# Graph network: neighbour means, edge network, weighted sum and three propagation hops

A Trainium2 kernel in Tile, and a series of changes to it. Each change is traced through the code, then its result is given.

Edges come in groups of up to 128, eight groups to a chunk, and `static_windows` gives each group the few 128-node blocks that its destinations may fall in. For each group `gather_pass` takes messages, in most passes source rows fetched by indirect DMA, VectorE builds a one-hot of the destinations, and TensorE adds one-hot times message into a PSUM tile per block, which `done` consumes after the block's last group. From block `dmin` on, `adjacency` also builds dense blocks in `t_adj`, and `hybrid_pass` uses these for all edges after the first 480 groups. The edge network makes one loop over chunks to collect batch statistics and a second one to apply them and sum. Dependencies between tiles order the engines, and `general` recomputes everything under `tc.If(bad > 0)` when a window check has failed.

## The inputs

The reference program's inputs, by name, type and shape:

~~~text
x: float32 [12500, 64]
src: int32 [212500]
dst: int32 [212500]
edge_attr_64: float32 [212500, 64]
edge_weight1: float32 [212500, 1]
L0_gnn_conv1_Wl: float32 [64, 64]
L0_gnn_conv1_bl: float32 [64]
L0_gnn_conv1_Wr: float32 [64, 64]
L0_gnn_mlp_W1: float32 [64, 64]
L0_gnn_mlp_b1: float32 [64]
L0_gnn_mlp_W2: float32 [64, 64]
L0_gnn_mlp_b2: float32 [64]
L0_gnn_conv2_Wl: float32 [64, 64]
L0_gnn_conv2_bl: float32 [64]
L0_gnn_conv2_Wr: float32 [64, 64]
L1_gnn_u: float32 [16, 64]
L1_gnn_W1: float32 [128, 64]
L1_gnn_b1: float32 [64]
L1_gnn_g1: float32 [64]
L1_gnn_be1: float32 [64]
L1_gnn_W2: float32 [128, 64]
L1_gnn_b2: float32 [64]
L1_gnn_g2: float32 [64]
L1_gnn_be2: float32 [64]
L2_gnn_weight: float32 [64, 64]
L2_gnn_h_bias: float32 [64]
L3_gnn_W: float32 [64, 64]
L3_gnn_b: float32 [64]
~~~

## The kernel

This version passes the check below. Parts that the changes do not touch are left out, as marked.

~~~python
from contextlib import ExitStack
import concourse.bass as bass
import concourse.tile as tile
from concourse import mybir
from concourse._compat import with_exitstack
from concourse.masks import make_identity
F32 = mybir.dt.float32
I32 = mybir.dt.int32
BF16 = mybir.dt.bfloat16
F16 = mybir.dt.float16
AF = mybir.ActivationFunctionType
ALU = mybir.AluOpType
AX = mybir.AxisListType
ET = mybir.EngineType
PSUM = bass.MemoryType.PSUM
P = 128
F = 64
T3 = 3 * F
D = 4
G0 = 480
BIG = 4.0e6
J = 8
CH = P * J
W = 128
EPS = 1e-5
MARGIN = 64
# ... lines 27 to 29 left out
IN_RANGE = "a node index, a flag, or the number of windows between two node indices"
def edge_groups(n_edges):
    out, e = [], 0
    while e < n_edges or len(out) % J:
        n = min(2 * P, n_edges - e)
        assert n % 2 == 0
        out += [(e, n // 2), (e + n // 2, n // 2)]
        e += n
    return out
def static_windows(n_nodes, n_edges):
    last = -(-n_nodes // P) * P - 1
    out = []
    for e, n in edge_groups(n_edges):
        lo = e * n_nodes // n_edges - MARGIN
        hi = (e + n) * n_nodes // n_edges + MARGIN
        lo, hi = min(max(lo, 0), last), min(max(hi, 0), last)
        if n < P:
            hi = last
        out.append((lo // P, hi // P - lo // P + 1))
    return out
class Net:
    def __init__(self, tc, aps, n_edges):
        self.tc, self.nc = tc, tc.nc
        self.x, self.src, self.dst, self.att, self.ea, self.wts, self.wbd, self.cols, self.rows, self.wins, self.edst, self.esrc, self.out = aps
        self.E = n_edges
        self.N = self.x.shape[0]
        self.NB = -(-self.N // P)
        self.NP = self.NB * P
        self.NG = self.src.shape[1]
        self.NCH = self.NG // J
        self.full = self.N // P
        self.tail = self.N - self.full * P
    def constants(self, const):
        nc = self.nc
        NG = self.NG
        self.srci = const.tile([P, NG], I32, name="srci")
        nc.sync.dma_start(self.srci, self.src)
        self.wt = const.tile([F, 11, F], F32, name="wt")
        nc.sync.dma_start(self.wt, self.wts)
        self.wb = const.tile([P, P], F32, name="wb")
        nc.scalar.dma_start(self.wb, self.wbd)
        self.col = const.tile([P, 8], F32, name="col")
        nc.sync.dma_start(self.col, self.cols)
        self.row = const.tile([P, 4, F], F32, name="row")
        nc.scalar.dma_start(self.row, self.rows)
        self.ident = const.tile([P, P], F32, name="ident")
        make_identity(nc, self.ident)
        self.i64 = self.ident[0:F, 0:F]
        self.identb = const.tile([P, P], BF16, name="identb")
        nc.vector.tensor_copy(self.identb, self.ident)
        self.bad = const.tile([P, 4], F32, name="bad")
        nc.vector.memset(self.bad, 0.0)
        iota_i = const.tile([P, 4 * P], I32, name="iota_i")
        nc.gpsimd.iota(iota_i, pattern=[[1, 4 * P]], base=0, channel_multiplier=0)
        self.iota = const.tile([P, 3 * P], F32, name="iota")
        nc.vector.tensor_copy(self.iota, iota_i[:, 0 : 3 * P])
        self.ramp = {}
        for n in (2, 3):
            w = -(-n * P // 6) * 2
            ramp = const.tile([P, 3, w + 2], F16, name=f"ramp{n}")
# ... lines 90 to 92 left out
        self.line = const.tile([P, 4 * P], F16, name="line")
        nc.vector.tensor_copy(self.line, iota_i)
        self.drel = const.tile([P, NG], F32, name="drel")
        self.epst = const.tile([P, 1], F32, name="epst")
        nc.vector.memset(self.epst, EPS)
        self.w1 = const.tile([P, F], F32, name="w1")
        self.w2 = const.tile([P, F], F32, name="w2")
# ... lines 100 to 102 left out
        self.wlr2 = const.tile([F, 2 * F], F32, name="wlr2")
        nc.vector.tensor_copy(self.wlr2, self.wt[:, WL2 : WR2 + 1, :].rearrange("p a f -> p (a f)"))
    def check_windows(self, prep):
        nc = self.nc
        NG = self.NG
        dsti = prep.tile([P, NG], I32, name="dsti")
        nc.scalar.dma_start(dsti, self.dst)
        wn = prep.tile([P, 2, NG], F32, name="wn")
# ... lines 111 to 113 left out
        over = prep.tile([P, NG], F32, name="over")
        nc.vector.tensor_tensor(over, self.drel, wn[:, 1, :], ALU.is_ge)
        under = prep.tile([P, NG], F32, name="under")
# ... lines 117 to 119 left out
    def verdict(self, pool, psum):
        nc = self.nc
        part = pool.tile([P, 1], F32, name="part")
        nc.vector.tensor_reduce(part, self.bad, AX.X, ALU.max)
        pt = psum.tile([1, P], F32, name="pt")
        nc.tensor.transpose(pt[0:1, :], part, self.ident)
        worst = pool.tile([1, 1], F32, name="worst")
        nc.vector.tensor_reduce(worst, pt[0:1, :], AX.X, ALU.max)
        badi = pool.tile([1, 1], I32, name="badi")
# ... lines 129 to 132 left out
    def row_bias(self, r, nb):
        return self.row[:, r, :][:, None, :].to_broadcast([P, nb, F])
    def affine(self, scale, bias, mean, var, gamma, beta):
        nc = self.nc
        nc.scalar.activation(scale, var, AF.Sqrt, bias=self.epst[0 : scale.shape[0], :])
        nc.vector.reciprocal(scale, scale)
        nc.vector.tensor_tensor(scale, scale, gamma, ALU.mult)
        nc.vector.tensor_tensor(bias, mean, scale, ALU.mult)
        nc.vector.tensor_tensor(bias, beta, bias, ALU.subtract)
    def edge_bn(self, pool, stats, n_stats):
        nc = self.nc
        col = self.col
        mv = pool.tile([P, 2], F32, name="mvh")
        nc.vector.bn_aggr(mv, stats[:, 0:n_stats, :].rearrange("p a b -> p (a b)"))
        mo = pool.tile([P, 2], F32, name="mo")
        nc.sync.dma_start(mo[0:F, :], mv[F:P, :])
        nc.scalar.dma_start(mo[F:P, :], mv[0:F, :])
        half = pool.tile([P, 3], F32, name="half")
# ... lines 151 to 155 left out
        sb = pool.tile([P, 2], F32, name="sb")
        self.affine(sb[:, 0:1], sb[:, 1:2], half[:, 0:1], half[:, 1:2], col[:, G1 : G1 + 1], col[:, BE1 : BE1 + 1])
        return sb
    def tail_stats(self, stats, n_stats, h):
        for q in range(J // 2):
            n = edge_groups(self.E)[(self.NCH - 1) * J + 2 * q][1]
            if n:
                self.nc.vector.bn_stats(stats[:, n_stats, :], h[:, q * P : q * P + n])
                n_stats += 1
        return n_stats
def together(main, n_main, side, n_side, start=0):
    made = 0
    for i, _ in enumerate(main):
        want = n_side * max(0, i + 1 - start) // max(1, n_main - start)
        while made < want and next(side, None) is None:
            made += 1
    for _ in side:
        pass
@with_exitstack
def fast(ctx: ExitStack, net: Net):
    tc, nc = net.tc, net.nc
    N, NB, NP, NG, NCH, E = net.N, net.NB, net.NP, net.NG, net.NCH, net.E
    wt, col, ident, i64, row = net.wt, net.col, net.ident, net.i64, net.row
    wins = static_windows(N, E)
    bmax = max(b0 + n - 1 for b0, n in wins[:G0])
    dmin = min(b0 for b0, _ in wins[G0:])
    HB = NB // 2
    assert NB % 2 == 0 and G0 % J == 0 and dmin <= bmax + 1
    keep = ctx.enter_context(tc.tile_pool(name="keep", bufs=1))
    psum = ctx.enter_context(tc.tile_pool(name="psum", bufs=1, space=PSUM))
    dram = ctx.enter_context(tc.tile_pool(name="dram", bufs=1, space=bass.MemoryType.DRAM))
    node = ctx.enter_context(tc.tile_pool(name="node", bufs=3))
    X = keep.tile([P, NB, F], F32, name="X")
# ... lines 189 to 193 left out
    rdeg = keep.tile([P, NB], F32, name="rdeg")
    dinv = keep.tile([P, NB], F32, name="dinv")
    dinv2 = keep.tile([P, NB], F32, name="dinv2")
    t_adj = dram.tile([NB - dmin, P, NB * P], BF16, name="t_adj")
    def split(parts, t, rest):
        hi, mid, lo = parts
        nc.scalar.copy(hi, t)
        nc.vector.tensor_tensor(rest, t, hi, ALU.subtract)
        nc.scalar.copy(mid, rest)
        nc.vector.tensor_tensor(lo, rest, mid, ALU.subtract)
    def thirds(t):
        return [t[..., i * F : (i + 1) * F] for i in range(3)]
    def gather_pass(work, n_groups, message, done, m=T3, close=None, closed=()):
        first, last = {}, {}
        for g, (b0, n) in enumerate(wins[:n_groups]):
            for b in range(b0, b0 + n):
                first.setdefault(b, g)
                last[b] = g
        ps = {}
        msg = None
        for g, (b0, n) in enumerate(wins[:n_groups]):
            c, j = divmod(g, J)
            if j == 0:
                msg = message(c)
            oh = work.tile([P, 3 * P + 6], BF16, name="oh", bufs=8)
            ramp = net.ramp[max(n, 2)]
            nc.vector.tensor_scalar(
                oh[:, 0 : 3 * ramp.shape[2]], ramp, net.drel[:, g : g + 1], None, ALU.is_equal
            )
            for b in range(b0, b0 + n):
                if first[b] == g:
                    ps[b] = psum.tile([P, T3 + 1], F32, name="ps", tag="agg", bufs=3)
                nc.tensor.matmul(
                    ps[b][:, 0:m], oh[:, (b - b0) * P : (b - b0 + 1) * P], msg[:, j, 0:m],
                    start=first[b] == g, stop=last[b] == g and b not in closed,
                )
            for b in range(b0, b0 + n):
                if last[b] == g:
                    if b in closed:
                        close(b, ps[b], False)
                    done(b, ps.pop(b))
            if j == J - 1:
                yield
    def hybrid_pass(work, adj, t, xs, done, loops):
        def close(b, ps, start):
            left = (NB if b >= dmin else 0) + (1 if loops else 0)
            for h in range(2 if b >= dmin else 0):
                at = adj.tile([P, HB, P], BF16, name="at")
                nc.sync.dma_start(
                    at, t_adj[b - dmin, :, h * HB * P : (h + 1) * HB * P].rearrange("p (s d) -> p s d", d=P)
                )
                for s in range(HB):
                    left -= 1
                    nc.tensor.matmul(ps[:, 0:T3], at[:, s, :], xs[:, h * HB + s, :], start=start, stop=left == 0)
                    start = False
            if loops:
                nc.tensor.matmul(ps[:, 0:T3], net.identb, xs[:, b, :], start=start, stop=True)
        def dense():
            for b in range(bmax + 1, NB):
                ps = psum.tile([P, T3], F32, name="pd", tag="blk", bufs=2)
                close(b, ps, True)
                done(b, ps)
                yield
        closed = range(0 if loops else dmin, NB)
        sums = gather_pass(work, G0, gathered(work, t), done, close=close, closed=closed)
        together(sums, G0 // J, dense(), NB - 1 - bmax)
    def summed(ps):
        r = node.tile([P, F], F32, name="sum3")
        nc.vector.tensor_reduce(r, ps[:, 0:T3].rearrange("p (t f) -> p f t", t=3), AX.X, ALU.add)
        return r
    def rows_of(table, out, g):
        nc.gpsimd.indirect_dma_start(
            out=out,
            out_offset=None,
            in_=table,
            in_offset=bass.IndirectOffsetOnAxis(ap=net.srci[:, g : g + 1], axis=0),
        )
    def gathered(work, table, m=T3, dtype=BF16):
        def message(c):
            msg = work.tile([P, J, m], dtype, name="msg", tag=f"msg{m}", bufs=4)
            for j in range(J):
                rows_of(table, msg[:, j, :], c * J + j)
            return msg
        return message
    def split_messages(work, t):
        msg = work.tile([P, J, T3], BF16, name="parts", bufs=4)
        rest = work.tile([P, J, F], F32, name="rest", bufs=2)
        split(thirds(msg), t, rest)
        return msg
    def table(name, m=T3, dtype=BF16):
        return dram.tile([NP, m], dtype, name=name)
    def to_table(t, xs, b, r):
        rest = node.tile([P, F], F32, name="nrest")
        split(thirds(xs[:, b, :]), r, rest)
        nc.sync.dma_start(t[b * P : (b + 1) * P, :], xs[:, b, :])
    def layernorm(b):
        st = node.tile([P, 6], F32, name="st")
        mv = node.tile([P, 2], F32, name="mv")
        nc.vector.bn_stats(st, X[:, b, :])
        nc.vector.bn_aggr(mv, st)
        sd = node.tile([P, 1], F32, name="sd")
        nc.scalar.activation(sd, mv[:, 1:2], AF.Sqrt, bias=net.epst)
        nc.vector.reciprocal(sd, sd)
        shift = node.tile([P, 1], F32, name="shift")
        nc.vector.scalar_tensor_tensor(shift, mv[:, 0:1], -1.0, sd, ALU.mult, ALU.mult)
        nc.scalar.activation(X[:, b, :], X[:, b, :], AF.Identity, bias=shift, scale=sd)
    def transposed(t):
        m = t.shape[1]
        pt = psum.tile([P, P], F32, name="pxt", tag="a")
        nc.tensor.transpose(pt[0:m, :], t, ident)
        xt = node.tile([P, P], F32, name="xt")
        nc.scalar.copy(xt[0:m, :], pt[0:m, :])
        return xt[0:m, :]
    def times(b, weight):
        xt = transposed(X[:, b, :])
        pr = psum.tile([P, F], F32, name="pr", tag="c", bufs=2)
        nc.tensor.matmul(pr, xt, weight, start=True, stop=True)
        return pr
    def mean_and_own(b, ps):
        cat = node.tile([P, 2 * F], F32, name="cat")
        nc.scalar.activation(cat[:, 0:F], summed(ps), AF.Copy, scale=rdeg[:, b : b + 1])
        nc.scalar.copy(cat[:, F : 2 * F], X[:, b, :])
        return transposed(cat)
    LQ = 125
    LC = E // LQ
    RW = N // LQ // D
    assert LQ * LC == E and LQ * RW * D == N
    KEYS = NB * D
    W0 = dmin * P // D
    n_win = N // D
    def adjacency(kl):
        key = kl.tile([P, n_win], F32, name="key")
        low = kl.tile([P, n_win], F16, name="low")
        t_keys = dram.tile([2 * E + 2 * P], F32, name="t_keys")
        starts = kl.tile([P, RW], I32, name="starts")
        with tc.tile_pool(name="prep", bufs=1) as prep:
            d = prep.tile([LQ, LC + 1], I32, name="d")
            nc.scalar.dma_start(d, bass.AP(tensor=net.edst.tensor, offset=net.edst.offset, ap=[[LC, LQ], [1, LC + 1]]))
            s = prep.tile([LQ, LC], I32, name="s")
            nc.scalar.dma_start(s, net.esrc.rearrange("(q c) -> q c", c=LC))
            df = prep.tile([LQ, LC + 1], F32, name="df")
            nc.vector.tensor_copy(df, d)
            base = prep.tile([LQ, 1], I32, name="base")
            nc.gpsimd.iota(base, pattern=[[0, 1]], base=RW * D, channel_multiplier=-RW * D)
            basef = prep.tile([LQ, 1], F32, name="basef")
            nc.vector.tensor_copy(basef, base)
            rel = prep.tile([LQ, LC], F16, name="rel")
            nc.vector.tensor_scalar(rel, df[:, 0:LC], basef, None, ALU.add)
            yield
            tmp = prep.tile([LQ, LC], I32, name="tmp")
# ... lines 344 to 346 left out
            less = prep.tile([LQ, 3 * RW + 1], F32, name="less")
            junk = prep.tile([LQ, LC], F16, name="junk")
# ... lines 349 to 354 left out
            off = prep.tile([LQ, 1], F32, name="off")
            nc.vector.tensor_scalar(off, less[:, 3 * RW : 3 * RW + 1], float(LC), None, ALU.is_lt)
            nc.vector.tensor_tensor(net.bad[0:LQ, 2:3], less[:, 0:1], off, ALU.max)
            shifts = prep.tile([P, P + 2], F32, name="shifts")
            nc.vector.memset(shifts, 0.0)
            nc.vector.tensor_copy(shifts[:, 1 : P + 1], ident)
            pst = psum.tile([P, RW + 1], F32, name="pst", tag="a")
            for i in range(3):
                at = (2 - i) * RW
                nc.tensor.matmul(
                    pst[0:LQ, :], shifts[0:LQ, i : i + LQ], less[:, at : at + RW + 1], start=i == 0, stop=i == 2
                )
            before = prep.tile([LQ, 1], I32, name="before")
            nc.gpsimd.iota(before, pattern=[[0, 1]], base=-LC, channel_multiplier=LC)
            beforef = prep.tile([LQ, 1], F32, name="beforef")
            nc.vector.tensor_copy(beforef, before)
            nc.vector.tensor_single_scalar(beforef, beforef, 0.0, ALU.max)
            st = prep.tile([LQ, RW + 1], F32, name="sts")
            nc.vector.tensor_scalar(st, pst[0:LQ, :], beforef, float(E), ALU.add, ALU.min)
            held = prep.tile([LQ, RW], F32, name="held")
            nc.vector.tensor_tensor(held, st[:, 1 : RW + 1], st[:, 0:RW], ALU.subtract)
            nc.vector.tensor_single_scalar(held, held, float(P), ALU.is_gt)
            nc.vector.tensor_reduce(net.bad[0:LQ, 3:4], held, AX.X, ALU.max)
            nc.vector.tensor_single_scalar(starts[0:LQ, :], st[:, 0:RW], 2.0, ALU.mult)
            yield
            kf = prep.tile([LQ, LC], F32, name="kf")
            pairs = prep.tile([LQ, LC, 2], F32, name="pairs")
            nc.vector.tensor_single_scalar(tmp, d[:, 0:LC], D.bit_length() - 1, ALU.arith_shift_right)
            nc.vector.tensor_single_scalar(kf, tmp, float(KEYS), ALU.mult)
            nc.vector.tensor_single_scalar(tmp, d[:, 0:LC], D - 1, ALU.bitwise_and)
            nc.vector.tensor_tensor(kf, kf, tmp, ALU.add)
            yield
            nc.vector.tensor_single_scalar(tmp, s, P.bit_length() - 1, ALU.arith_shift_right)
            nc.vector.scalar_tensor_tensor(kf, tmp, float(D), kf, ALU.mult, ALU.add)
            nc.vector.tensor_single_scalar(tmp, s, P - 1, ALU.bitwise_and)
            nc.vector.tensor_copy(pairs[:, :, 1], tmp)
            yield
            nc.gpsimd.iota(tmp, pattern=[[1, LC]], base=0, channel_multiplier=LC)
            nc.vector.tensor_scalar(df[:, 0:LC], tmp, float(G0 * P), BIG, ALU.is_lt, ALU.mult)
            nc.vector.tensor_tensor(pairs[:, :, 0], kf, df[:, 0:LC], ALU.add)
            nc.scalar.dma_start(t_keys[0 : 2 * E].rearrange("(q c) -> q c", c=2 * LC), pairs.rearrange("q c t -> q (c t)"))
            none = prep.tile([1, 2 * P], F32, name="none")
            nc.vector.memset(none, 0.0)
            nc.vector.memset(none.rearrange("a (p t) -> a p t", t=2)[:, :, 0], BIG)
            nc.scalar.dma_start(t_keys[2 * E : 2 * E + 2 * P].rearrange("(a c) -> a c", a=1), none)
            yield
        with tc.tile_pool(name="rows", bufs=1) as rows:
            first = rows.tile([LQ, RW], I32, name="first")
            nc.gpsimd.iota(first, pattern=[[KEYS, RW]], base=0, channel_multiplier=KEYS * RW)
            firstf = rows.tile([LQ, RW], F32, name="firstf")
            nc.vector.tensor_copy(firstf, first)
            edges = rows.tile([LQ, RW, P, 2], F32, name="edges")
            for r in range(RW):
                nc.gpsimd.indirect_dma_start(
                    out=edges[:, r, :, :].rearrange("q c t -> q (c t)"),
                    out_offset=None,
                    in_=t_keys.rearrange("(a b) -> a b", b=1),
                    in_offset=bass.IndirectOffsetOnAxis(ap=starts[0:LQ, r : r + 1], axis=0),
# ... lines 413 to 415 left out
            for r in range(RW):
                here = edges[:, r, :, 0]
                nc.vector.tensor_scalar(here, here, firstf[:, r : r + 1], None, ALU.subtract)
                pe = psum.tile([P, 2, P], F32, name="ped", tag="a")
                for i in range(2):
                    nc.tensor.transpose(pe[:, i, 0:LQ], edges[:, r, :, i], ident[0:LQ, 0:LQ])
                nc.scalar.copy(key.rearrange("p (q r) -> p q r", r=RW)[:, :, r], pe[:, 0, 0:LQ])
                nc.scalar.copy(low.rearrange("p (q r) -> p q r", r=RW)[:, :, r], pe[:, 1, 0:LQ])
                if r % 5 == 4:
                    yield
        yield "ready"
        with tc.tile_pool(name="build", bufs=1) as build:
            for b in range(dmin, NB):
                w0, w1 = b * P // D, min((b + 1) * P // D, n_win)
                a = build.tile([P, NB, P], BF16, name="a", bufs=2)
                if w1 < (b + 1) * P // D:
                    nc.vector.memset(a[:, :, (w1 - w0) * D : P], 0.0)
                for w in range(w0, w1):
                    i = (w - w0) % J
                    if i == 0:
                        n = min(J, w1 - w)
                        lows = build.tile([P, J, P], BF16, name="lows", bufs=3)
# ... lines 438 to 443 left out
                    keys = build.tile([P, KEYS], BF16, name="keys", bufs=4)
                    nc.vector.tensor_scalar(keys, net.line[:, 0:KEYS], key[:, w : w + 1], None, ALU.is_equal)
                    pb = psum.tile([P, KEYS], F32, name="pb", tag="blk", bufs=2)
# ... lines 447 to 454 left out
    def conv1(b, ps):
# ... lines 456 to 459 left out
        for weight, bias, func in ((net.w1, BL1, AF.Relu), (wt[:, M1, :], BM1, AF.Relu), (wt[:, M2, :], BM2, AF.Identity)):
            p1 = psum.tile([F, P], F32, name="p1", tag="c", bufs=2)
            nc.tensor.matmul(p1, weight, h, start=True, stop=True)
            h = node.tile([F, P], F32, name="h1")
            nc.scalar.activation(h, p1, func, bias=col[0:F, bias : bias + 1])
        pr = psum.tile([P, 2 * F], F32, name="pr2", tag="c", bufs=2)
# ... lines 466 to 471 left out
    with tc.tile_pool(name="xs0", bufs=1) as xp:
        xs = xp.tile([P, NB, T3], BF16, name="xs")
        with tc.tile_pool(name="work0", bufs=1) as work, tc.tile_pool(name="kl", bufs=1) as kl:
            with tc.tile_pool(name="wins", bufs=1) as prep:
                net.check_windows(prep)
                XC = J
                for b0 in range(0, NB, XC):
                    nb = min(XC, NB - b0)
                    parts = prep.tile([P, XC, T3 + 2], BF16, name="xparts", bufs=2)
                    rest = prep.tile([P, XC, F], F32, name="xrest", bufs=2)
                    split(thirds(parts[:, 0:nb, :]), X[:, b0 : b0 + nb, :], rest[:, 0:nb, :])
                    nc.vector.memset(parts[:, 0:nb, T3 : T3 + 2], 1.0)
                    nc.sync.dma_start(t_x[b0 * P : (b0 + nb) * P, :].rearrange("(b p) f -> p b f", p=P), parts[:, 0:nb, :])
            made = adjacency(kl)
            sums = gather_pass(work, NG, gathered(work, t_x, T3 + 2), conv1, m=T3 + 1)
            ahead = 0
            for step in made:
                if step == "ready":
                    break
                if next(sums, 0) is None:
                    ahead += 1
            together(sums, NCH - ahead, made, n_build)
        nc.scalar.activation(dinv, dinv2, AF.Sqrt)
        nc.vector.reciprocal(dinv, dinv)
        nc.vector.reciprocal(dinv2, dinv2)
        t_y = table("t_y", F, F32)
        def conv2(b, ps):
            nc.vector.scalar_tensor_tensor(X[:, b, :], summed(ps), rdeg[:, b : b + 1], X[:, b, :], ALU.mult, ALU.add)
            layernorm(b)
            pr = times(b, wt[:, W1A, :])
            yr = node.tile([P, F], F32, name="yr")
            nc.vector.tensor_tensor(yr, pr, row[:, R1, :], ALU.add)
            nc.sync.dma_start(t_y[b * P : (b + 1) * P, :], yr)
        with tc.tile_pool(name="work1", bufs=1) as work, tc.tile_pool(name="adj1", bufs=3) as adj:
            hybrid_pass(work, adj, t_h, xs, conv2, False)
    HC = J // 2 * P
    t_e = dram.tile([NCH, P, HC], F32, name="t_e")
    t_a = table("t_a", F, F32)
    with tc.tile_pool(name="keep1", bufs=1) as keep1, tc.tile_pool(name="work2", bufs=2) as work:
        hT = keep1.tile([F, NP], F32, name="hT")
        stats = keep1.tile([P, NCH + J // 2, 6], F32, name="stats")
        n_stats = 0
        message = gathered(work, t_y, F, F32)
        for c in range(NCH):
            ec = work.tile([P, HC], F32, name="ec", bufs=3)
            nc.sync.dma_start(ec, net.ea[c])
            msg = message(c)
            pe = psum.tile([P, HC], F32, name="pe", tag="c", bufs=2)
            for q in range(J // 2):
                at = slice(q * P, (q + 1) * P)
                both = msg[:, 2 * q : 2 * q + 2, :].rearrange("p s f -> p (s f)")
                nc.tensor.matmul(pe[:, at], net.wb, ec[:, at], start=True, stop=False)
                nc.tensor.matmul(pe[:, at], both, ident, start=False, stop=True)
            h = work.tile([P, HC], F32, name="h", bufs=3)
            nc.scalar.copy(h, pe)
            nc.scalar.dma_start(t_e[c], h)
            if c < NCH - 1:
                nc.vector.bn_stats(stats[:, n_stats, :], h)
                n_stats += 1
            else:
                n_stats = net.tail_stats(stats, n_stats, h)
        sb = net.edge_bn(keep1, stats, n_stats)
        def silu_message(c):
            h = work.tile([P, HC], F32, name="h", bufs=3)
            nc.sync.dma_start(h, t_e[c])
            s = work.tile([P, HC], F32, name="s")
            nc.scalar.activation(s, h, AF.Sigmoid, bias=sb[:, 1:2], scale=sb[:, 0:1])
            z = work.tile([P, HC], F32, name="z")
            nc.vector.tensor_scalar(z, h, sb[:, 0:1], sb[:, 1:2], ALU.mult, ALU.add)
            nc.vector.tensor_tensor(z, z, s, ALU.mult)
            pm = psum.tile([P, HC], F32, name="pm", tag="blk", bufs=2)
            for q in range(J // 2):
                nc.tensor.transpose(pm[:, q * P : (q + 1) * P], z[:, q * P : (q + 1) * P], ident)
            return split_messages(work, pm.rearrange("p (j f) -> p j f", j=J))
        nst = keep1.tile([F, NB, 6], F32, name="nst")
        def update(b, ps):
            ct = mean_and_own(b, ps)
            ph = psum.tile([F, P], F32, name="ph", tag="c", bufs=2)
            nc.tensor.matmul(ph, net.w2, ct, start=True, stop=True)
            at = slice(b * P, (b + 1) * P)
            nc.scalar.activation(hT[:, at], ph, AF.Identity, bias=col[0:F, B2 : B2 + 1])
            nc.vector.bn_stats(nst[:, b, :], hT[:, b * P : min(b * P + P, N)])
        for _ in gather_pass(work, NG, silu_message, update):
            pass
        nmv = keep1.tile([F, 2], F32, name="nmv")
        nc.vector.bn_aggr(nmv, nst.rearrange("p a b -> p (a b)"))
        nsb = keep1.tile([F, 2], F32, name="nsb")
        net.affine(nsb[:, 0:1], nsb[:, 1:2], nmv[:, 0:1], nmv[:, 1:2], col[0:F, G2 : G2 + 1], col[0:F, BE2 : BE2 + 1])
        for b0 in range(0, NB, 4):
            nb = min(4, NB - b0)
            n = nb * P
            at = slice(b0 * P, b0 * P + n)
            s = work.tile([F, 4 * P], F32, name="ns", tag="wide", bufs=4)
            nc.scalar.activation(s[:, 0:n], hT[:, at], AF.Sigmoid, bias=nsb[:, 1:2], scale=nsb[:, 0:1])
            z = work.tile([F, 4 * P], F32, name="nz", tag="wide", bufs=4)
            nc.vector.tensor_scalar(z[:, 0:n], hT[:, at], nsb[:, 0:1], nsb[:, 1:2], ALU.mult, ALU.add)
            nc.vector.tensor_tensor(z[:, 0:n], z[:, 0:n], s[:, 0:n], ALU.mult)
            pz = psum.tile([P, 4, F], F32, name="pz", tag="agg", bufs=3)
            for i in range(nb):
# ... lines 571 to 573 left out
            st = node.tile([P, 4, 6], F32, name="st4", bufs=2)
            mv = node.tile([P, 4, 2], F32, name="mv4", bufs=2)
# ... lines 576 to 578 left out
            sd = node.tile([P, 4], F32, name="sd4", bufs=2)
            nc.scalar.activation(sd[:, 0:nb], mv[:, 0:nb, 1], AF.Sqrt, bias=net.epst)
            nc.vector.reciprocal(sd[:, 0:nb], sd[:, 0:nb])
            for i in range(nb):
                nc.vector.tensor_scalar(
                    X[:, b0 + i, :], X[:, b0 + i, :], mv[:, i, 0:1], sd[:, i : i + 1], ALU.subtract, ALU.mult
                )
            pt = psum.tile([F, 4 * P], F32, name="px4", tag="blk", bufs=2)
            for i in range(nb):
                nc.tensor.transpose(pt[:, i * P : (i + 1) * P], X[:, b0 + i, :], ident)
            xt = work.tile([F, 4 * P], F32, name="xt4", tag="wide", bufs=4)
            nc.scalar.copy(xt[:, 0:n], pt[:, 0:n])
            pr = psum.tile([P, 4, F], F32, name="pr4", tag="c", bufs=2)
            for i in range(nb):
                nc.tensor.matmul(pr[:, i, :], xt[:, i * P : (i + 1) * P], wt[:, WG2, :], start=True, stop=True)
            ar = work.tile([P, 4, F], F32, name="ar")
# ... lines 595 to 597 left out
    with tc.tile_pool(name="xs3", bufs=2) as xp:
        xs = xp.tile([P, NB, T3], BF16, name="xs")
        def weighted_sum(b, ps):
            nc.vector.tensor_tensor(X[:, b, :], X[:, b, :], summed(ps), ALU.add)
            layernorm(b)
            pr = times(b, wt[:, WG3, :])
            gr = node.tile([P, F], F32, name="gr")
            nc.vector.tensor_scalar(gr, pr, dinv[:, b : b + 1], None, ALU.mult)
            to_table(t_g, xs, b, gr)
        with tc.tile_pool(name="work3", bufs=1) as work:
            attf = work.tile([P, NG], F32, name="attf")
            nc.scalar.dma_start(attf, net.att)
            a_rows = gathered(work, t_a, F, F32)
            def weighted(c):
                msg = a_rows(c)
                by = attf[:, c * J : (c + 1) * J][:, :, None].to_broadcast([P, J, F])
                nc.vector.tensor_tensor(msg, msg, by, ALU.mult)
                return split_messages(work, msg)
            for _ in gather_pass(work, NG, weighted, weighted_sum):
                pass
        with tc.tile_pool(name="work4", bufs=1) as work, tc.tile_pool(name="adj4", bufs=3) as adj:
            for hop in range(3):
                final = hop == 2
                t_next = None if final else table(f"t_g{hop + 1}")
                xs_next = None if final else xp.tile([P, NB, T3], BF16, name="xs")
                def hopped(b, ps, final=final, t_next=t_next, xs_next=xs_next):
                    total = summed(ps)
                    if not final:
                        gr = node.tile([P, F], F32, name="gr")
# ... lines 627 to 638 left out
def general(ctx: ExitStack, net: Net):
    tc, nc = net.tc, net.nc
    N, NB, NP, NG, NCH, E = net.N, net.NB, net.NP, net.NG, net.NCH, net.E
# ... lines 642 to 644 left out
    keep = ctx.enter_context(tc.tile_pool(name="gkeep", bufs=1))
    psum = ctx.enter_context(tc.tile_pool(name="gpsum", bufs=2, space=PSUM))
    dram = ctx.enter_context(tc.tile_pool(name="gdram", bufs=1, space=bass.MemoryType.DRAM))
    attf = keep.tile([P, NG], F32, name="gattf")
    nc.scalar.dma_start(attf, net.att)
    X = keep.tile([P, NB, F], F32, name="gX")
# ... lines 651 to 654 left out
    G = keep.tile([P, NB, F], F32, name="gG")
    aggT = keep.tile([F + 1, NP + W], F32, name="aggT")
    dinv = keep.tile([P, NB], F32, name="gdinv")
    dinv2 = keep.tile([P, NB], F32, name="gdinv2")
    pick = keep.tile([F + 1, F], F32, name="pick")
    nc.vector.memset(pick, 0.0)
    nc.vector.memset(pick[F : F + 1, :], 1.0)
    drel = keep.tile([P, NG], F32, name="gdrel")
    d3 = drel.rearrange("p (c j) -> p c j", j=J)
    lo = keep.tile([P, NCH], F32, name="lo")
    nspan = keep.tile([P, NCH], F32, name="nspan")
    with tc.tile_pool(name="gprep", bufs=1) as prep:
        dsti = prep.tile([P, NG], I32, name="gdsti")
        nc.scalar.dma_start(dsti, net.dst)
        nc.vector.tensor_copy(drel, dsti)
        for op, res in ((ALU.min, lo), (ALU.max, nspan)):
            part = prep.tile([P, NCH], F32, name="gpart", bufs=2)
            nc.vector.tensor_reduce(part, d3, AX.X, op)
            for c0 in range(0, NCH, P):
                n = min(P, NCH - c0)
                pt = psum.tile([P, P], F32, name="gpt", tag="a")
                nc.tensor.transpose(pt[0:n, :], part[:, c0 : c0 + n], ident)
                m1 = prep.tile([P, 1], F32, name="m1", bufs=2)
                nc.vector.tensor_reduce(m1[0:n, :], pt[0:n, :], AX.X, op)
                pb = psum.tile([P, P], F32, name="gpb", tag="b")
# ... lines 680 to 683 left out
    win = keep.tile([1, NCH], I32, name="win")
    nc.vector.tensor_copy(win, lo[0:1, :])
    count = keep.tile([1, NCH], I32, name="count")
# ... lines 687 to 689 left out
    work = ctx.enter_context(tc.tile_pool(name="gwork", bufs=1))
    node = ctx.enter_context(tc.tile_pool(name="gnode", bufs=2))
    def segment_sum(message, m=F, weighted=False):
        nc.vector.memset(aggT[0:m, :], 0.0)
        with tc.For_i(0, NCH, 1) as c:
# ... lines 695 to 699 left out
            pos = work.tile([1, 1], I32, name="pos")
            nc.vector.tensor_copy(pos, win[0:1, bass.ds(c, 1)])
            idx = work.tile([P, J], I32, name="idx")
            nc.vector.tensor_copy(idx, net.srci[:, here])
            rel = work.tile([P, J], F32, name="rel")
            nc.vector.tensor_copy(rel, drel[:, here])
            wgt = None
            if weighted:
                wgt = work.tile([P, J], F32, name="wgt")
                nc.vector.tensor_copy(wgt, attf[:, here])
            msg = work.tile([P, J, m], F32, name="gmsg", tag="gmsg")
            message(c, idx, msg)
            with tc.For_i(0, n_win, 1):
                oh = work.tile([P, J, W], F32, name="goh")
# ... lines 714 to 720 left out
                pa = psum.tile([F + 1, W], F32, name="pa", tag="agg")
# ... lines 722 to 729 left out
                nc.vector.tensor_scalar(pos, pos, float(W), None, ALU.add)
    def gathered(table, m=F):
        def message(c, idx, msg):
            if m > F:
                nc.vector.memset(msg[:, :, F:m], 1.0)
            for j in range(J):
                nc.gpsimd.indirect_dma_start(
                    out=msg[:, j, 0:F],
                    out_offset=None,
                    in_=table,
                    in_offset=bass.IndirectOffsetOnAxis(ap=idx[:, j : j + 1], axis=0),
                )
        return message
    def table(name):
        return dram.tile([NP, F], F32, name=name)
    def to_table(t, b0, nb, r):
        nc.sync.dma_start(t[b0 * P : (b0 + nb) * P, :].rearrange("(b p) f -> p b f", p=P), r)
    def x_transposed(b0, nb):
        pt = psum.tile([F, 4 * P], F32, name="gpxt", tag="a")
        for i in range(nb):
            nc.tensor.transpose(pt[:, i * P : (i + 1) * P], X[:, b0 + i, :], ident)
        xt = node.tile([F, 4 * P], F32, name="gxt")
        nc.scalar.copy(xt[:, 0 : nb * P], pt[:, 0 : nb * P])
        return xt
    def mean_transposed(b0, nb):
        n = nb * P
        at = slice(b0 * P, b0 * P + n)
        pd = psum.tile([F, 4 * P], F32, name="pd", tag="a")
        nc.tensor.matmul(pd[:, 0:n], pick, aggT[:, at], start=True, stop=True)
        rd = node.tile([F, 4 * P], F32, name="rd")
        nc.vector.tensor_single_scalar(rd[:, 0:n], pd[:, 0:n], 1.0, ALU.max)
        nc.vector.reciprocal(rd[:, 0:n], rd[:, 0:n])
        nc.vector.tensor_tensor(rd[:, 0:n], rd[:, 0:n], aggT[0:F, at], ALU.mult)
        return rd
    def to_rows(t, nb, weight):
        pr = psum.tile([P, 4, F], F32, name="gpr", tag="b")
        for i in range(nb):
            nc.tensor.matmul(pr[:, i, :], t[:, i * P : (i + 1) * P], weight, start=True, stop=True)
        return pr[:, 0:nb, :]
    def layernorm(b0, nb):
        st = node.tile([P, 4, 6], F32, name="gst")
        mv = node.tile([P, 4, 2], F32, name="gmv")
# ... lines 772 to 774 left out
        sd = node.tile([P, 4], F32, name="gsd")
# ... lines 776 to 782 left out
    pdeg = psum.tile([P, NB], F32, name="pdeg", tag="b")
# ... lines 784 to 790 left out
    for b0, nb in groups:
# ... lines 792 to 794 left out
        p1 = psum.tile([F, 4 * P], F32, name="gp1", tag="c")
        nc.tensor.matmul(p1[:, 0:n], wt[:, WR1, :], xt[:, 0:n], start=True, stop=False)
        nc.tensor.matmul(p1[:, 0:n], wt[:, WL1, :], mean[:, 0:n], start=False, stop=True)
        h = node.tile([F, 4 * P], F32, name="gh1", tag="t", bufs=3)
        nc.scalar.activation(h[:, 0:n], p1[:, 0:n], AF.Relu, bias=col[0:F, BL1 : BL1 + 1])
        for weight, bias, func in ((M1, BM1, AF.Relu), (M2, BM2, AF.Identity)):
            p2 = psum.tile([F, 4 * P], F32, name="gp2", tag="c")
            nc.tensor.matmul(p2[:, 0:n], wt[:, weight, :], h[:, 0:n], start=True, stop=True)
            h = node.tile([F, 4 * P], F32, name="gh2", tag="t", bufs=3)
            nc.scalar.activation(h[:, 0:n], p2[:, 0:n], func, bias=col[0:F, bias : bias + 1])
        hr = node.tile([P, 4, F], F32, name="ghr", tag="r")
# ... lines 806 to 812 left out
    for b0, nb in groups:
# ... lines 814 to 818 left out
        yr = node.tile([P, 4, F], F32, name="gyr", tag="r")
        nc.vector.tensor_tensor(yr[:, 0:nb, :], to_rows(xt, nb, wt[:, W1A, :]), net.row_bias(R1, nb), ALU.add)
        to_table(t_y, b0, nb, yr[:, 0:nb, :])
    HC = J // 2 * P
    t_e = dram.tile([NCH, P, HC], F32, name="gt_e")
    stats = keep.tile([P, NCH + J // 2, 6], F32, name="gstats")
    message = gathered(t_y)
    def edges(c):
        ec = work.tile([P, HC], F32, name="gec")
        h = work.tile([P, HC], F32, name="gh")
        idx = work.tile([P, J], I32, name="gidx")
        msg = work.tile([P, J, F], F32, name="gmsg2", tag="gmsg")
# ... lines 831 to 835 left out
        pe = psum.tile([P, HC], F32, name="gpe", tag="c")
# ... lines 837 to 849 left out
    def silu_message(c, idx, msg):
        h = work.tile([P, HC], F32, name="gh")
        nc.sync.dma_start(h, t_e[bass.ds(c, 1)].rearrange("a p n -> (a p) n"))
        s = work.tile([P, HC], F32, name="gs")
        nc.scalar.activation(s, h, AF.Sigmoid, bias=sb[:, 1:2], scale=sb[:, 0:1])
        z = work.tile([P, HC], F32, name="gz")
        nc.vector.tensor_scalar(z, h, sb[:, 0:1], sb[:, 1:2], ALU.mult, ALU.add)
        nc.vector.tensor_tensor(z, z, s, ALU.mult)
        pm = psum.tile([P, HC], F32, name="gpm", tag="c")
        for q in range(J // 2):
            nc.tensor.transpose(pm[:, q * P : (q + 1) * P], z[:, q * P : (q + 1) * P], ident)
        nc.scalar.copy(msg.rearrange("p j f -> p (j f)"), pm)
    segment_sum(silu_message)
    nst = keep.tile([F, len(groups), 6], F32, name="gnst")
    for g, (b0, nb) in enumerate(groups):
# ... lines 865 to 867 left out
        ph = psum.tile([F, 4 * P], F32, name="gph", tag="c")
# ... lines 869 to 873 left out
    nmv = keep.tile([F, 2], F32, name="gnmv")
    nc.vector.bn_aggr(nmv, nst.rearrange("p a b -> p (a b)"))
    nsb = keep.tile([F, 2], F32, name="gnsb")
    net.affine(nsb[:, 0:1], nsb[:, 1:2], nmv[:, 0:1], nmv[:, 1:2], col[0:F, G2 : G2 + 1], col[0:F, BE2 : BE2 + 1])
    t_a = table("gt_a")
    for b0, nb in groups:
        n = nb * P
        at = slice(b0 * P, b0 * P + n)
        s = node.tile([F, 4 * P], F32, name="gns", tag="t", bufs=3)
        nc.scalar.activation(s[:, 0:n], aggT[0:F, at], AF.Sigmoid, bias=nsb[:, 1:2], scale=nsb[:, 0:1])
        z = node.tile([F, 4 * P], F32, name="gnz", tag="t", bufs=3)
# ... lines 885 to 890 left out
        ar = node.tile([P, 4, F], F32, name="gar", tag="r")
# ... lines 892 to 894 left out
    def scaled(r, b0, nb, by):
        gb = G[:, b0 : b0 + nb, :]
        nc.vector.tensor_tensor(gb, r, by[:, b0 : b0 + nb][:, :, None].to_broadcast([P, nb, F]), ALU.mult)
        return gb
# ... lines 899 to 928 left out
def kernel_body(ctx: ExitStack, tc: tile.TileContext, aps, n_edges: int):
    nc = tc.nc
    net = Net(tc, aps, n_edges)
    const = ctx.enter_context(tc.tile_pool(name="const", bufs=1))
    net.constants(const)
    fast(net)
    with tc.tile_pool(name="check", bufs=1) as pool, tc.tile_pool(name="cpsum", bufs=1, space=PSUM) as psum:
        bad = net.verdict(pool, psum)
    with tc.If(bad > 0):
        general(net)
def kernel(**inputs):
# ... lines 940 to 943 left out
    N = a["x"].shape[0]
    E = a["src"].shape[0]
    NG = len(edge_groups(E))
    NCH = NG // J
    slot = np.concatenate([g * P + np.arange(n) for g, (_, n) in enumerate(edge_groups(E))])
    def by_group(v, fill):
        padded = np.full(NG * P, fill, v.dtype)
        padded[slot] = v.reshape(-1)
        return np.ascontiguousarray(padded.reshape(NG, P).T)
# ... lines 953 to 989 left out
    args = [
        nc.dram_tensor(k, v.shape, mybir.dt.from_np(v.dtype), kind="ExternalInput").ap()
        for k, v in arrays.items()
    ]
    out = nc.dram_tensor("out_0", (N, F), F32, kind="ExternalOutput").ap()
# ... lines 995 to 999 left out
~~~

## The check

Each version is built for the chip and then run in the instruction-level simulator with its race detector on. The run must end, and the outputs must be finite and agree with the reference within bounds. A version can fail by a data race (a PSUM bank conflict among them), a semaphore race, a deadlock, NaN or inf, wrong values, a read of memory that it has not written, or a refusal by the build. The simulator fills memory that was never written with NaN and refuses most reads of bytes that still belong to an earlier tile. Tile gives a tile its slot at its first write; tiles of one tag take their slots in the order in which the code first writes them, while other ready work may be reordered; a deadlock over slots is found when the kernel is built.

## Change 1, to the kernel above

~~~diff
--- before.py
+++ after.py
@@ -254,8 +254,8 @@
                 close(b, ps, True)
                 done(b, ps)
                 yield
-        closed = range(0 if loops else dmin, NB)
-        sums = gather_pass(work, G0, gathered(work, t), done, close=close, closed=closed)
+        needs = close if loops else lambda b, ps, start: close(b, ps, start) if b >= dmin else None
+        sums = gather_pass(work, G0, gathered(work, t), done, close=needs)
         together(sums, G0 // J, dense(), NB - 1 - bmax)
     def summed(ps):
         r = node.tile([P, F], F32, name="sum3")
~~~

The change drops the `closed` range from `hybrid_pass` and instead passes `gather_pass` a `close` callable, `needs`, that itself decides by block whether to add the dense terms. Two things are to be checked: whether the `stop` flag on a block's last gather matmul agrees with the matmuls that follow into `ps[b]`, and whether `gather_pass` calls `close` for every block that needs its `t_adj` or loop terms.

In `gather_pass` a block's last gather matmul has `stop=last[b] == g and b not in closed`, and the call now leaves `closed` at its default `()`. The second condition is true for every block, so the group closes there. The guard `if b in closed:` is false for every block, so no matmul follows into `ps[b]` and the flag agrees with what is issued.

That guard is also the only way to `close(b, ps[b], False)`, so `needs` is never entered. The pass covers groups 0 to 479; edges from `G0 * P` = 61,440 on reach a block only through the `t_adj` matmuls in `close`. Group 479's `hi` lies 64 nodes above the node share of edge 61,440 and group 480's `lo` 64 below it, so `dmin <= bmax`. `dense()` starts at `bmax + 1` and skips blocks `dmin` to `bmax`. `conv2` receives their sums without the dense part. A pass with `loops` also loses the `net.identb` term for each block up to `bmax`.

Verdict: it gives wrong values.

Result: the version gave wrong values.

~~~text
output 0 (12500, 64): relative error 5.040e-02 (under 2e-2 is asked for); farthest at (3696, 32): 2.2998125553131104 for 0.6706074476242065
~~~

## Change 2, to the kernel above

This one passes the check and is taken as given; a later change starts from it.

~~~diff
--- before.py
+++ after.py
@@ -203,7 +203,15 @@
         nc.vector.tensor_tensor(lo, rest, mid, ALU.subtract)
     def thirds(t):
         return [t[..., i * F : (i + 1) * F] for i in range(3)]
-    def gather_pass(work, n_groups, message, done, m=T3, close=None, closed=()):
+    OW = 3 * P + 6
+    def ramp_of(*groups):
+        return net.ramp[max(2, *(wins[g][1] for g in groups))]
+    def one_hot(oh, g, ramp):
+        nc.vector.tensor_scalar(oh[:, 0 : 3 * ramp.shape[2]], ramp, net.drel[:, g : g + 1], None, ALU.is_equal)
+    def chunk_ramp(c):
+        ramp = ramp_of(*range(c * J, (c + 1) * J))
+        return ramp, 3 * ramp.shape[2]
+    def gather_pass(work, n_groups, message, done, m=T3, close=None, closed=(), ready=None):
         first, last = {}, {}
         for g, (b0, n) in enumerate(wins[:n_groups]):
             for b in range(b0, b0 + n):
@@ -512,7 +520,13 @@
         stats = keep1.tile([P, NCH + J // 2, 6], F32, name="stats")
         n_stats = 0
         message = gathered(work, t_y, F, F32)
+        t_oh = dram.tile([NCH, P, J * OW], BF16, name="t_oh")
         for c in range(NCH):
+            ramp, width = chunk_ramp(c)
+            ohs = work.tile([P, J * OW], BF16, name="ohs", bufs=3)
+            for j in range(J):
+                one_hot(ohs[:, j * width : (j + 1) * width], c * J + j, ramp)
+            nc.scalar.dma_start(t_oh[c, :, 0 : J * width], ohs[:, 0 : J * width])
             ec = work.tile([P, HC], F32, name="ec", bufs=3)
             nc.sync.dma_start(ec, net.ea[c])
             msg = message(c)
~~~

## Change 3, on top of change 2

~~~diff
--- before.py
+++ after.py
@@ -223,11 +223,13 @@
             c, j = divmod(g, J)
             if j == 0:
                 msg = message(c)
-            oh = work.tile([P, 3 * P + 6], BF16, name="oh", bufs=8)
-            ramp = net.ramp[max(n, 2)]
-            nc.vector.tensor_scalar(
-                oh[:, 0 : 3 * ramp.shape[2]], ramp, net.drel[:, g : g + 1], None, ALU.is_equal
-            )
+            if ready is None:
+                oh = work.tile([P, OW], BF16, name="oh", bufs=8)
+                one_hot(oh, g, ramp_of(g))
+            else:
+                if j == 0:
+                    ohs = ready(c)
+                oh = ohs[:, j, :]
             for b in range(b0, b0 + n):
                 if first[b] == g:
                     ps[b] = psum.tile([P, T3 + 1], F32, name="ps", tag="agg", bufs=3)
@@ -548,11 +550,8 @@
         def silu_message(c):
             h = work.tile([P, HC], F32, name="h", bufs=3)
             nc.sync.dma_start(h, t_e[c])
-            s = work.tile([P, HC], F32, name="s")
-            nc.scalar.activation(s, h, AF.Sigmoid, bias=sb[:, 1:2], scale=sb[:, 0:1])
             z = work.tile([P, HC], F32, name="z")
-            nc.vector.tensor_scalar(z, h, sb[:, 0:1], sb[:, 1:2], ALU.mult, ALU.add)
-            nc.vector.tensor_tensor(z, z, s, ALU.mult)
+            nc.scalar.activation(z, h, AF.Silu, bias=sb[:, 1:2], scale=sb[:, 0:1])
             pm = psum.tile([P, HC], F32, name="pm", tag="blk", bufs=2)
             for q in range(J // 2):
                 nc.tensor.transpose(pm[:, q * P : (q + 1) * P], z[:, q * P : (q + 1) * P], ident)
~~~

The change lets `gather_pass` take its one-hots from `ready` when that is given, and computes `z` in `silu_message` with one `AF.Silu` activation. Two things are to be checked: whether callers that leave `ready` unset still get an `oh` covering every window their matmuls slice, and whether `AF.Silu` with `sb` as scale and bias equals the former product of affine value and sigmoid.

`ramp_of(g)` is `net.ramp[max(2, wins[g][1])]`, and the removed lines took `net.ramp[max(n, 2)]` with `n` from the same entry of `wins`, so both pick one ramp. `OW` is `3 * P + 6`, the former width of `oh`, and `one_hot` writes the same `3 * ramp.shape[2]` columns from `net.drel[:, g : g + 1]`. The matmuls still slice up to `n * P` columns. The printed calls, `gather_pass(work, NG, silu_message, update)` among them, pass no `ready`, so each group takes the first branch and gets its own `oh` from eight buffers.

The removed lines formed y as `h` times `sb[:, 0:1]` plus `sb[:, 1:2]` and multiplied it by the sigmoid of the same y. The Trainium skill's page "ScalarE: Activation LUTs" gives an activation as the function of scale times input plus bias and lists `Silu`, which is y times sigmoid(y). The scale and bias columns are the same ones, so `z` agrees up to table rounding, and the transposes into `pm` read it in F32 from the same tile.

Verdict: it passes the check.

Result: the version passed the check.

## Change 4, on top of change 3

~~~diff
--- before.py
+++ after.py
@@ -564,7 +564,11 @@
             at = slice(b * P, (b + 1) * P)
             nc.scalar.activation(hT[:, at], ph, AF.Identity, bias=col[0:F, B2 : B2 + 1])
             nc.vector.bn_stats(nst[:, b, :], hT[:, b * P : min(b * P + P, N)])
-        for _ in gather_pass(work, NG, silu_message, update):
+        def one_hots(c):
+            ohs = work.tile([P, J, OW], BF16, name="ohs", bufs=3)
+            nc.scalar.dma_start(ohs, t_oh[c].rearrange("p (j w) -> p j w", j=J))
+            return ohs
+        for _ in gather_pass(work, NG, silu_message, update, ready=one_hots):
             pass
         nmv = keep1.tile([F, 2], F32, name="nmv")
         nc.vector.bn_aggr(nmv, nst.rearrange("p a b -> p (a b)"))
~~~

The change has the second edge pass load each chunk's one-hots from `t_oh` as a `[P, J, OW]` tile and hand them to `gather_pass` through `ready`. Two things are to be checked: whether every element of `t_oh[c]` that `one_hots` loads has been written, and whether group `j` lies at offset `j * OW` in the row that the first edge loop stored.

`chunk_ramp(c)` sets `width` to `3 * ramp.shape[2]`, and the first edge loop stores only `t_oh[c, :, 0 : J * width]` of a row's `J * OW` = 3,120 columns. A third window needs a group that straddles the middle of a window, one group in every 128 nodes; a chunk without one, such as chunk 0 with its first `lo` values clamped to 0 where its 1,024 edges end below node 192, uses the two-window ramp. There `w` is 86 and the tile has `w + 2` = 88 columns per third, so `width` is at most 264 and at most 2,112 columns are stored. `one_hots` loads `t_oh[c]` whole, so at least 1,008 columns on each of 128 partitions come from DRAM that nothing wrote, which is NaN.

Group `j` was stored from column `j * width`, while the view `"p (j w) -> p j w"` takes it from `j * OW`: for group 1, column 390 against at most 264. This second fault acts only in the matmuls. The load in `ready(c)` precedes them and meets the unwritten columns first.

Verdict: it produces NaN or inf.

Result: the version produced NaN or inf.

~~~text
NonfiniteError: t_oh_40974 has 135168 nan elements, 33.84615384615385%
~~~

## Change 5, to the kernel above

~~~diff
--- before.py
+++ after.py
@@ -394,8 +394,7 @@
             nc.vector.tensor_tensor(pairs[:, :, 0], kf, df[:, 0:LC], ALU.add)
             nc.scalar.dma_start(t_keys[0 : 2 * E].rearrange("(q c) -> q c", c=2 * LC), pairs.rearrange("q c t -> q (c t)"))
             none = prep.tile([1, 2 * P], F32, name="none")
-            nc.vector.memset(none, 0.0)
-            nc.vector.memset(none.rearrange("a (p t) -> a p t", t=2)[:, :, 0], BIG)
+            nc.vector.memset(none, BIG)
             nc.scalar.dma_start(t_keys[2 * E : 2 * E + 2 * P].rearrange("(a c) -> a c", a=1), none)
             yield
         with tc.tile_pool(name="rows", bufs=1) as rows:
~~~

The change fills the whole padding tile `none` with `BIG`, where before only the key entries were `BIG` and the source entries were zero. Two things are to be checked: whether padding entries still match no column of `keys`, and whether a source entry of `BIG`, copied into the F16 tile `low`, leaves `lows` and the products made from it finite and unchanged.

`here` is a key minus `firstf`, and `keys` compares it with `net.line[:, 0:KEYS]`, whose values lie below 512. `KEYS` fits those 512 columns, so `NB` is at most 128, `n_win` at most 4,096 and `firstf` below 2,097,152. A padding key of `BIG` = 4.0e6 stays above 1,900,000 after the subtraction and matches no column.

Real source entries are `s` masked with `P - 1`, so 0 to 127. Each window reads `P` pairs from its start in `t_keys`, whatever number of edges it owns; a final window with fewer than 128 edges left before `E` runs on into `t_keys[2 * E : 2 * E + 2 * P]`. The odd entries there are now 4.0e6. The transposes carry them as F32 into `pe[:, 1, 0:LQ]`, still finite. Then `nc.scalar.copy(low.rearrange("p (q r) -> p q r", r=RW)[:, :, r], pe[:, 1, 0:LQ])` writes them to `low`, an F16 tile whose largest finite value is 65,504. `low` holds inf in every padding slot, although the matching `keys` row is zero.

Verdict: it produces NaN or inf.

Result: the version produced NaN or inf.

~~~text
NonfiniteError: low_254 has 7168 nonfinite elements, 8.75%
~~~

## Change 6, on top of change 3

~~~diff
--- before.py
+++ after.py
@@ -204,13 +204,9 @@
     def thirds(t):
         return [t[..., i * F : (i + 1) * F] for i in range(3)]
     OW = 3 * P + 6
-    def ramp_of(*groups):
-        return net.ramp[max(2, *(wins[g][1] for g in groups))]
-    def one_hot(oh, g, ramp):
+    def one_hot(oh, g):
+        ramp = net.ramp[max(wins[g][1], 2)]
         nc.vector.tensor_scalar(oh[:, 0 : 3 * ramp.shape[2]], ramp, net.drel[:, g : g + 1], None, ALU.is_equal)
-    def chunk_ramp(c):
-        ramp = ramp_of(*range(c * J, (c + 1) * J))
-        return ramp, 3 * ramp.shape[2]
     def gather_pass(work, n_groups, message, done, m=T3, close=None, closed=(), ready=None):
         first, last = {}, {}
         for g, (b0, n) in enumerate(wins[:n_groups]):
@@ -225,7 +221,7 @@
                 msg = message(c)
             if ready is None:
                 oh = work.tile([P, OW], BF16, name="oh", bufs=8)
-                one_hot(oh, g, ramp_of(g))
+                one_hot(oh, g)
             else:
                 if j == 0:
                     ohs = ready(c)
@@ -524,11 +520,10 @@
         message = gathered(work, t_y, F, F32)
         t_oh = dram.tile([NCH, P, J * OW], BF16, name="t_oh")
         for c in range(NCH):
-            ramp, width = chunk_ramp(c)
-            ohs = work.tile([P, J * OW], BF16, name="ohs", bufs=3)
+            ohs = work.tile([P, J, OW], BF16, name="ohs", bufs=3)
             for j in range(J):
-                one_hot(ohs[:, j * width : (j + 1) * width], c * J + j, ramp)
-            nc.scalar.dma_start(t_oh[c, :, 0 : J * width], ohs[:, 0 : J * width])
+                one_hot(ohs[:, j, :], c * J + j)
+            nc.scalar.dma_start(t_oh[c], ohs.rearrange("p j w -> p (j w)"))
             ec = work.tile([P, HC], F32, name="ec", bufs=3)
             nc.sync.dma_start(ec, net.ea[c])
             msg = message(c)
@@ -564,7 +559,11 @@
             at = slice(b * P, (b + 1) * P)
             nc.scalar.activation(hT[:, at], ph, AF.Identity, bias=col[0:F, B2 : B2 + 1])
             nc.vector.bn_stats(nst[:, b, :], hT[:, b * P : min(b * P + P, N)])
-        for _ in gather_pass(work, NG, silu_message, update):
+        def one_hots(c):
+            ohs = work.tile([P, J, OW], BF16, name="ohs", bufs=3)
+            nc.scalar.dma_start(ohs, t_oh[c].rearrange("p (j w) -> p j w", j=J))
+            return ohs
+        for _ in gather_pass(work, NG, silu_message, update, ready=one_hots):
             pass
         nmv = keep1.tile([F, 2], F32, name="nmv")
         nc.vector.bn_aggr(nmv, nst.rearrange("p a b -> p (a b)"))
~~~

The change gives each group's one-hot its own ramp in a fixed `OW`-wide slot of `ohs`, stores the whole tile in `t_oh`, and reloads it for the second edge pass through `ready`. Two things are to be checked: whether the columns that the matmuls slice from `ohs[:, j, :]` are those that `one_hot` filled, and whether every column of `ohs` that the store reads has been written.

`one_hot(ohs[:, j, :], c * J + j)` fills the first `3 * ramp.shape[2]` columns of slot `j`, with the ramp of that group's own window count. The store flattens `"p j w -> p (j w)"` and the reload splits by the same `OW`, so slot `j` returns to its place, and the matmuls slice its first `n * P` columns, which the ramp covers.

The store `nc.scalar.dma_start(t_oh[c], ohs.rearrange("p j w -> p (j w)"))` reads all 390 columns of each slot. `wins[G0:]` is not empty, so there are more than 61,440 edges, and `net.line` with 512 columns keeps `NB` to 128. Group 0's 128 edges then cover under 35 nodes, `hi` is below 100, and it uses the two-window ramp, at most 3 * 88 = 264 columns. Columns 264 to 389 of slot 0 have no writer; in chunk 0 their bytes still belong to tiles of pools closed earlier, such as `at` in `adj1`. The first store already reads them. No matmul slices these columns, so a chip would take no harm; the simulator's rule is what breaks.

Verdict: it reads memory that it has not written, or goes out of bounds.

Result: the version read memory that it had not written, or went out of bounds.

~~~text
RuntimeError: Attempt to read data for sbuf tensor ohs_40975 (id: 6626) accessed memory that's potentially conflicting with
  - at_40888 (line 247, id: 6616)
~~~
